# A change to a kernel

A Trainium2 kernel in raw Bass. Each change is traced through the code before it is run; then its result is given, and at the end why.

## The inputs

From the reference program:

~~~python
kernel_name = 'mk_gnn_resnorm_d4_gnn_r8_2075d3'
~~~

The reference program's inputs, by name, type and shape:

~~~text
x: float32 [12500, 32]
src: int32 [212500]
dst: int32 [212500]
edge_attr_32: float32 [212500, 32]
edge_weight: float32 [212500]
L0_gnn_weight: float32 [32, 32]
L1_gnn_W1: float32 [64, 32]
L1_gnn_b1: float32 [32]
L1_gnn_gamma1: float32 [32]
L1_gnn_beta1: float32 [32]
L1_gnn_W2: float32 [32, 32]
L1_gnn_b2: float32 [32]
L1_gnn_gamma2: float32 [32]
L1_gnn_beta2: float32 [32]
L2_gnn_W1: float32 [32, 64]
L2_gnn_b1: float32 [64]
L2_gnn_W2: float32 [64, 32]
L2_gnn_b2: float32 [32]
L3_gnn_lin0_w: float32 [32, 32]
L3_gnn_lin0_b: float32 [32]
L3_gnn_en1_w: float32 [128, 32]
L3_gnn_en1_b: float32 [128]
L3_gnn_en2_w: float32 [1024, 128]
L3_gnn_en2_b: float32 [1024]
L3_gnn_conv_bias: float32 [32]
L3_gnn_gru_wih: float32 [96, 32]
L3_gnn_gru_whh: float32 [96, 32]
L3_gnn_gru_bih: float32 [96]
L3_gnn_gru_bhh: float32 [96]
~~~

## The kernel

This version passes the check below. Parts that the changes do not touch are left out, as marked.

~~~python
from contextlib import ExitStack
import numpy as np
import concourse.bass as bass
from concourse import mybir
ALU = mybir.AluOpType
ACT = mybir.ActivationFunctionType
AX = mybir.AxisListType.X
F32 = mybir.dt.float32
BF16 = mybir.dt.bfloat16
I32 = mybir.dt.int32
P = 128
N = 12500
D = 32
# ... lines 14 to 21 left out
G = 16
NG = -(-((E + NB * (P - 1)) // P) // G)
# ... lines 24 to 42 left out
GD = G * D
def build(nc, a, out):
# ... lines 45 to 81 left out
    with top:
# ... lines 83 to 90 left out
        before = sb("before", [P, P])
# ... lines 92 to 150 left out
        with Phase('keys') as ph:
# ... lines 152 to 217 left out
            with nc.Block() as block:
                @block.vector
                def _(dve):
# ... lines 221 to 230 left out
                    def find(n, s):
                        cols = bass.ds(n * HG, HG)
                        wide = [P, HG, LO]
                        dve.tensor_tensor(hit_lo[s][:, :, :], iota_b16[:, None, 0:LO].broadcast_to(wide),
                                          lo16[1][:, cols][:, :, None].broadcast_to(wide), ALU.is_equal)
                        wide = [P, HG, NB]
                        for k in range(2):
                            ins = dve.tensor_tensor(hit_b[k][s][:, :, :], iota_b16[:, None, 0:NB].broadcast_to(wide),
                                                    bucket16[k][:, cols][:, :, None].broadcast_to(wide), ALU.is_equal)
# ... lines 240 to 330 left out
        def order(other, bucket_d, lo_d, recs, R, start, cols_of, blank_from):
# ... lines 332 to 335 left out
            with Phase('order_' + other) as ph:
# ... lines 337 to 363 left out
                with nc.Block() as block:
                    @block.sync
                    def _(sp):
# ... lines 367 to 369 left out
                        with sp.Fori(0, NCH // 2) as i:
                            for s in range(2):
# ... lines 372 to 374 left out
                                sp.dma_start(bk[s][0:K, :],
                                             chunk(bucket_d, c)[None, :].broadcast_to([K, CHUNK])).then_inc(keys_in[s], 16)
# ... lines 377 to 388 left out
                    def _(dve):
# ... lines 390 to 397 left out
                        with dve.Fori(0, NCH // 2) as i:
                            for s in range(2):
# ... lines 400 to 404 left out
                                for n in range(CHUNK // PIECE):
# ... lines 406 to 408 left out
                                    dve.tensor_tensor_scan(run[0:K, :], hit[0:K, cols],
                                                           p_zero[0:K, 0:1].broadcast_to([K, PIECE]), begin,
# ... lines 411 to 417 left out
                                dve.tensor_tensor(own[:, :, :], p_pos[:, :].rearrange("p (a t) -> p a t", t=CC),
                                                  turn16[:, :, None].broadcast_to([P, SPAN, CC]), ALU.mult)
# ... lines 420 to 439 left out
                    def _(act):
                        with act.Fori(0, NCH // 2) as i:
                            for s in range(2):
                                act.wait_ge(rec_in[s], i * 48 + 48)
                                ins = act.copy(rec[s][:, :, 0].bitcast(I32), far[s][:, :])
                                if R == SR:
                                    act.copy(rec[s][:, :, 2], wgt[s][:, :])
                                act.copy(rec[s][:, :, 1], lot[s][:, :]).then_inc(packed, 1)
# ... lines 448 to 487 left out
        def across(name, of, rows=P):
            size = of.shape[0]
            t = sb(name, [rows, size])
            weights.append((t, [(t[:, :], of[None, :].broadcast_to([rows, size]))]))
# ... lines 492 to 548 left out
        def per_bucket(t):
            return t[:, :, None].broadcast_to([LO, NB, D])
        def layer_norm(tag, y, to):
            with Phase(tag) as ph:
# ... lines 553 to 555 left out
                with nc.Block() as block:
# ... lines 557 to 570 left out
                    def _(act):
# ... lines 572 to 574 left out
                        act.activation(v[:, :], v[:, :], ACT.Sqrt, bias=eps_t[0:LO, :],
                                       scale=1.0 / D).then_inc(rooted, 1)
                ph.end()
        def node_products(tag, source, rhs, take):
            with Phase(tag) as ph:
# ... lines 580 to 583 left out
                with nc.Block() as block:
# ... lines 585 to 603 left out
                    def _(act):
                        for q in range(Q):
# ... lines 606 to 608 left out
                            act.copy(turned[q % 2][:, :], p_t[q % 2][:, 0:LO]).then_inc(c_ok, 1)
# ... lines 610 to 630 left out
        class EdgeNetwork:
            def __init__(self, ph):
# ... lines 633 to 641 left out
                self.parted, self.turned, self.copied, self.mapped, self.relued, self.fetched, self.storing = (
                    ph.sem(n) for n in ("parted", "turned", "copied", "mapped", "relued", "fetched", "storing"))
# ... lines 644 to 648 left out
            def start_act(self, act):
                act.sem_inc(self.copied, 2)
# ... lines 651 to 666 left out
            def part(self, dve, i, s):
                dve.wait_ge(self.rec_in[s], i * 16 + 16)
                dve.wait_ge(self.copied, i * 2 + (s + 1))
# ... lines 670 to 672 left out
            def turn(self, pe, i, s):
                g = i * 2 + s
                pe.wait_ge(self.parted, g + 3)
                pe.wait_ge(self.copied, g + 1)
# ... lines 677 to 679 left out
            def times(self, pe, i, s):
                g = i * 2 + s
                pe.wait_ge(self.copied, g + 3)
# ... lines 683 to 686 left out
            def copy(self, act, i, s):
                g = i * 2 + s
                act.wait_ge(self.turned, g + 1)
                act.wait_ge(self.mapped, g * 4 + 4)
                act.copy(self.attr_t[s][:, :], self.p_t[s][:, :]).then_inc(self.copied, 1)
# ... lines 692 to 790 left out
        with Phase("l0") as ph:
            SETS, SPAN = NBUF, 2 * NBUF
            TURNS = NG // SPAN
# ... lines 794 to 796 left out
            xg = [ph.sb(f"xg{r}", [P, G, D]) for r in range(SETS)]
# ... lines 798 to 805 left out
            with nc.Block() as block:
# ... lines 807 to 831 left out
                def _(act):
                    def clear(s):
                        act.copy(p_sum[s][0:LO, :], blank[:, :]).then_inc(cleared, 1)
# ... lines 835 to 838 left out
                    with act.Fori(0, NG // 2) as i:
                        for s in range(2):
                            net.copy(act, i, s)
# ... lines 842 to 845 left out
                def _(pool):
                    with pool.Fori(0, NG // SETS) as i:
                        for r in range(SETS):
# ... lines 849 to 851 left out
                            for j in range(G):
                                pool.indirect_dma_start(
                                    xg[r][:, j, :], None, table[:, :],
                                    bass.IndirectOffsetOnAxis(ap=mt[r][:, j, 0:1].bitcast(I32), axis=0)).then_inc(rows_in[r], 16)
                @block.vector
                def _(dve):
# ... lines 858 to 881 left out
                    dve.tensor_tensor(window[:, :].rearrange("o (m r) -> o m r", r=G), by_group,
                                      by_group[:, :, 0:1].broadcast_to([1, NG, G]), ALU.subtract).then_inc(windowed, 1)
# ... lines 884 to 894 left out
                def _(pe):
                    def step(i, n):
# ... lines 897 to 902 left out
                        for j in range(G):
                            at = pe.snap(row_regs[j], min_val=0, max_val=(G - 1) * D)
                            ins = pe.matmul(p_sum[s][0:LO, bass.ds(at, D)], hit[r][:, j, :], xg[r][:, j, :],
# ... lines 906 to 914 left out
        with Phase("pairs") as ph:
# ... lines 916 to 931 left out
            meta_in, made, rowed, spread, turned, copied, found, looked, kept, stored = (ph.sem(n) for n in (
                "meta_in", "made", "rowed", "spread", "turned", "copied", "found", "looked", "kept", "stored"))
# ... lines 934 to 937 left out
            with nc.Block() as block:
# ... lines 939 to 981 left out
                def _(act):
                    for c in range(TC):
                        act.wait_ge(turned, c + 1)
                        act.copy(place_t[:, c * P:(c + 1) * P], p_b[c % 2][:, 0:P]).then_inc(copied, 1)
                @block.tensor
                def _(pe):
# ... lines 988 to 992 left out
                    for c in range(TC):
                        if c >= 2:
                            pe.wait_ge(copied, c - 1)
                        pe.transpose(p_b[c % 2][:, 0:P], meta[:, c * P:(c + 1) * P, 1], ident[:, :]).then_inc(turned, 1)
                    pe.wait_ge(copied, TC)
# ... lines 998 to 1028 left out
        with Phase("l1a") as ph:
            SETS, SPAN = NBUF, 2 * NBUF
            TURNS = NG // SPAN
            mt = [ph.sb(f"mt{r}", [P, G, SR]) for r in range(SETS)]
            xg = [ph.sb(f"xg{r}", [P, GD]) for r in range(SETS)]
# ... lines 1034 to 1042 left out
            hits, turned, copied, near, ready, squared, tallied, begun = (ph.sem(n) for n in (
                "hits", "turned", "copied", "near", "ready", "squared", "tallied", "begun"))
            PARTS = G // 4
            AHEAD_F = SETS - 1
            with nc.Block() as block:
# ... lines 1048 to 1060 left out
                def _(pool):
                    pool.sem_inc(ready, SETS)
                    with pool.Fori(0, NG // SETS) as i:
                        for r in range(SETS):
# ... lines 1065 to 1067 left out
                            for j in range(G):
                                pool.indirect_dma_start(
                                    xg[r][:, j * D:(j + 1) * D], None, table[:, :],
                                    bass.IndirectOffsetOnAxis(ap=mt[r][:, j, 0:1].bitcast(I32), axis=0)).then_inc(rows_in[r], 16)
                @block.scalar
                def _(act):
                    def copies(g):
                        for k in range(PARTS):
                            act.wait_ge(turned, (g + SETS) * PARTS + (k + 1))
                            act.wait_ge(near, g * PARTS + (k + 1))
                            act.copy(hit_t[k % 2][:, :], p_t[k % 2][0:LO, :]).then_inc(copied, 1)
# ... lines 1079 to 1083 left out
                    act.sem_inc(copied, 2)
# ... lines 1085 to 1094 left out
                def _(pe):
                    pe.sem_inc(near, 2)
                    pe.sem_inc(turned, SETS * PARTS)
                    with pe.Fori(0, TURNS) as i:
                        for n in range(SPAN):
# ... lines 1100 to 1104 left out
                            def turn(k):
                                pe.wait_ge(copied, g * PARTS + (k + 1))
# ... lines 1107 to 1111 left out
                            for k in range(PARTS):
                                if k + 1 < PARTS:
                                    turn(k + 1)
                                pe.wait_ge(copied, g * PARTS + (k + 3))
# ... lines 1116 to 1122 left out
                def _(dve):
                    def find(g, i, r):
                        dve.wait_ge(meta_in[r], i * 16 + 16)
                        dve.wait_ge(turned, (g + 1) * PARTS)
# ... lines 1127 to 1129 left out
                    def join(g, i, r, s, kept):
                        dve.wait_ge(near, g * PARTS + (PARTS + 2))
                        dve.wait_ge(rows_in[r], i * (16 * G) + 16 * G)
                        dve.wait_ge(stored[s], kept)
                        dve.tensor_tensor(h[s][:, :], p_h[s][:, :], xg[r][:, :], ALU.add).then_inc(ready, 1)
# ... lines 1135 to 1163 left out
        def norm_terms(dve, s, q, g, be, b, mean, var, root, rooted, scale, shift, varied):
# ... lines 1165 to 1176 left out
            dve.tensor_tensor(scale, g, var, ALU.mult)
            dve.tensor_tensor(mean, b, mean, ALU.subtract)
            dve.drain()
            dve.tensor_tensor(shift, scale, mean, ALU.mult)
# ... lines 1181 to 1212 left out
        with Phase("l1b") as ph:
            RING, TURNS = 4, NG // 4
            LAST = NG - 4 * TURNS
            mt = [ph.sb(f"mt{r}", [P, G, SR]) for r in range(RING)]
            h = [ph.sb(f"h{r}", [P, GD]) for r in range(RING)]
# ... lines 1218 to 1223 left out
            in_ = [ph.sem(f"in_{r}") for r in range(RING)]
# ... lines 1225 to 1227 left out
            with nc.Block() as block:
                @block.sync
                def _(sp):
# ... lines 1231 to 1237 left out
                    with sp.Fori(0, TURNS) as i:
                        for r in range(RING):
# ... lines 1240 to 1243 left out
                def _(pe):
# ... lines 1245 to 1259 left out
                    pe.sem_inc(turned, RING)
                    turn(0, 0)
                    with pe.Fori(0, TURNS) as i:
                        for r in range(RING):
                            turn(i + (r + 1) // RING, (r + 1) % RING)
# ... lines 1265 to 1270 left out
                def _(act):
                    def relu(i, r):
                        s, g = r % 2, i * 4 + r
                        act.wait_ge(turned, g + (RING + 1))
                        act.wait_ge(tallied, g + 1)
                        act.activation(act_t[s][:, :], p_t[s][:, :], ACT.Relu, bias=shift1[:, :],
                                       scale=scale1[:, :]).then_inc(relued, 1)
# ... lines 1278 to 1285 left out
                    with act.Fori(0, TURNS) as i:
                        for r in range(RING):
                            relu(i + (r + 1) // RING, (r + 1) % RING)
# ... lines 1289 to 1294 left out
                def _(dve):
# ... lines 1296 to 1298 left out
                    def join(i, r, again=True, next_to=True):
                        s, g = r % 2, i * 4 + r
                        dve.wait_ge(masked, g + (RING + 1))
# ... lines 1302 to 1304 left out
                        dve.tensor_tensor(h2[s][:, :].rearrange("p (t f) -> p t f", f=D),
                                          p_h[s][:, :].rearrange("p (t f) -> p t f", f=D),
                                          real[s][:, :, None].broadcast_to([P, G, D]), ALU.mult).then_inc(ready, 1)
                        if next_to:
                            mask(i + (r + 1) // RING, (r + 1) % RING)
# ... lines 1310 to 1316 left out
                    dve.sem_inc(masked, RING)
                    mask(0, 0)
                    for r in range(RING):
                        join(0, r, again=r >= 2)
                    with dve.Fori(1, TURNS) as i:
                        for r in range(RING):
# ... lines 1323 to 1352 left out
        with Phase("l1c") as ph:
# ... lines 1354 to 1360 left out
            with nc.Block() as block:
# ... lines 1362 to 1377 left out
                def _(dve):
                    wide, spread = [P, G, D], [P, G, LO]
                    dve.memset(p_acc[:, :], 0.0).then_inc(cleared, 1)
                    with dve.Fori(0, NG // SETS) as i:
                        for r in range(SETS):
                            dve.wait_ge(in_[r], i * 32 + 32)
                            v = h[r][:, :].rearrange("p (t f) -> p t f", f=D)
                            dve.tensor_tensor(v, v, scale2[:, None, :].broadcast_to(wide), ALU.mult)
                            dve.tensor_tensor(hit[r][:, :, :], iota_lo[:, None, :].broadcast_to(spread),
                                              mt[r][:, :, 1:2].broadcast_to(spread), ALU.is_equal).then_inc(hits, 1)
                            dve.drain()
                            dve.tensor_tensor(v, v, shift2[:, None, :].broadcast_to(wide), ALU.add).then_inc(moved, 1)
# ... lines 1390 to 1450 left out
        with Phase("l2w") as ph:
# ... lines 1452 to 1457 left out
            with nc.Block() as block:
# ... lines 1459 to 1484 left out
                def _(act):
                    for n in range(Q + 1):
                        if n < Q:
# ... lines 1488 to 1490 left out
                            act.copy(turned[n % 2][:, :], p_t[n % 2][:, 0:LO]).then_inc(c_ok, 1)
# ... lines 1492 to 1511 left out
        with nc.Block() as block:
            @block.vector
            def _(dve):
                dve.tensor_tensor(f3(V), f3(ACC), b22r[0:LO, None, :].broadcast_to([LO, NB, D]), ALU.add)
                dve.drain()
                dve.tensor_scalar(V[:, :], V[:, :], 0.0, None, ALU.max)
        residual("l2n", V)
        room = sb("room", [P, max(RB * G * D, 2 * W)])
        STATE = room[0:LO, 0:2 * W].rearrange("l (b f) -> l b f", f=2 * D)
        slots = room[:, 0:RB * G * D]
        msg = slots.rearrange("p (t f) -> p t f", f=D)
        state_t = sb("state_t", [P, Q * LO])
        none = sb("none", [LO, G * D])
        window_d = off_s
        with nc.Block() as block:
            @block.vector
            def _(dve):
                dve.memset(none[:, :], 0.0)
        def first_state(dve, q, p):
            return dve.tensor_tensor(f3(V)[:, 4 * q:4 * q + 4, :], p[0].rearrange("l (b f) -> l b f", f=D),
                                     lin0b[0:LO, None, :].broadcast_to([LO, 4, D]), ALU.add)
        node_products("l3i", X, [lin0], first_state)
        with nc.Block() as block:
            @block.vector
            def _(dve):
                dve.tensor_scalar(V[:, :], V[:, :], 0.0, None, ALU.max)
                by_group = off_d[:, :].rearrange("o (m r) -> o m r", r=G)
                dve.tensor_tensor(window_d[:, :].rearrange("o (m r) -> o m r", r=G), by_group,
                                  by_group[:, :, 0:1].broadcast_to([1, PG, G]), ALU.subtract)
        class StateProducts:
            def __init__(self, ph):
                self.p_t = ph.ps("sp_t", [P, 512])
                self.p_b = ph.ps("sp_b", [P, 512])
                self.t_ok, self.c_ok, self.b_ok, self.taken, self.stored = (
                    ph.sem(n) for n in ("st_ok", "sc_ok", "sb_ok", "staken", "sstored"))
            def turn(self, pe, q):
                if q >= 1:
                    pe.wait_ge(self.c_ok, q)
                pe.transpose(self.p_t[:, 0:LO], V[:, q * P:(q + 1) * P], ident[0:LO, 0:LO]).then_inc(self.t_ok, 1)
            def copy(self, act, q):
                act.wait_ge(self.t_ok, q + 1)
                act.copy(STATE[:, 4 * q:4 * q + 4, 0:D], f3(V)[:, 4 * q:4 * q + 4, :])
                act.copy(state_t[:, q * LO:(q + 1) * LO], self.p_t[:, 0:LO]).then_inc(self.c_ok, 1)
            def times(self, pe, q):
                pe.wait_ge(self.c_ok, q + 1)
                if q >= 1:
                    pe.wait_ge(self.taken, q)
                pe.matmul(self.p_b[0:LO, 0:P], state_t[:, q * LO:(q + 1) * LO], en2b[:, :],
                          start=True, stop=True).then_inc(self.b_ok, 1)
            def take(self, dve, q):
                dve.wait_ge(self.b_ok, q + 1)
                dve.tensor_copy(STATE[:, 4 * q:4 * q + 4, D:2 * D],
                                self.p_b[0:LO, 0:P].rearrange("l (b f) -> l b f", f=D)).then_inc(self.taken, 1)
            def store(self, sp):
                rows = wide_table[0:N, :].rearrange("(l b) f -> l b f", b=NB)
                for q in range(Q):
                    sp.wait_ge(self.taken, q + 1)
                    sp.dma_start(rows[:, 4 * q:4 * q + 4, :], STATE[:, 4 * q:4 * q + 4, :]).then_inc(self.stored, 16)
                sp.wait_ge(self.stored, 16 * Q)
        with Phase("l3s") as ph:
            products = StateProducts(ph)
            with nc.Block() as block:
                @block.sync
                def _(sp):
                    products.store(sp)
                @block.tensor
                def _(pe):
                    products.turn(pe, 0)
                    for q in range(Q):
                        if q + 1 < Q:
                            products.turn(pe, q + 1)
                        products.times(pe, q)
                @block.scalar
                def _(act):
                    for q in range(Q):
                        products.copy(act, q)
                @block.vector
                def _(dve):
                    for q in range(Q):
                        products.take(dve, q)
                    for _ in range(PLACE):
                        dve.drain()
            ph.end()
        with nc.Fori(0, STEPS) as step:
# ... lines 1596 to 1602 stand in the diff
                hid = [ph.sb(f"hid{s}", [P, G * P]) for s in range(2)]
                xg = [ph.sb(f"xg{s}", [P, G, 3 * D]) for s in range(2)]
                apart = [ph.sb(f"apart{s}", [P, G, LO]) for s in range(2)]
                prod = [ph.sb(f"prod{r}", [P, D, D + 1]) for r in range(RING)]
                rest = [ph.sb(f"rest{r}", [P, REST]) for r in range(RING)]
                p_w = [ph.ps(f"p_w{s}", [P, HD]) for s in range(2)]
                p_sum = [ph.ps(f"p_sum{s}", [P, G * D]) for s in range(2)]
                meta_in = [ph.sem(f"meta_in{s}") for s in range(2)]
                lo_in = [ph.sem(f"lo_in{s}") for s in range(2)]
                hid_in = [ph.sem(f"hid_in{s}") for s in range(2)]
                rows_in = [ph.sem(f"rows_in{s}") for s in range(2)]
                distances, hits, mats, used, copied, pooled, msgs, joined, biased, summed, added, cleared, begun = (ph.sem(n) for n in (
                    "distances", "hits", "mats", "used", "copied", "pooled", "msgs", "joined", "biased",
                    "summed", "added", "cleared", "begun"))
# ... lines 1617 to 1627 stand in the diff
                        def fetch(g, s, first=False):
                            if not first:
                                sp.wait_ge(joined, g * PARTS + 1)
                                sp.sem_inc(begun, 1)
                            sp.dma_start(mt[s][:, :, :], dst_meta[:, bass.ds(g * G, G), :]).then_inc(meta_in[s], 16)
                        def fetch_lo(g, s):
                            sp.wait_ge(summed, g * G + 1)
                            sp.sem_inc(begun, 1)
                            sp.dma_start(lo[s][:, :], pair_lo[:, bass.ds(g * G, G)]).then_inc(lo_in[s], 16)
                        def fetch_hid(g, s):
                            sp.wait_ge(mats, g * G + G)
                            sp.sem_inc(begun, 1)
                            sp.dma_start(hid[s][:, :], hid_t[:, bass.ds(g * (G * P), G * P)]).then_inc(hid_in[s], 16)
                        fetch(0, 0, first=True)
                        fetch_hid(0, 0)
                        fetch(1, 1, first=True)
                        fetch_lo(0, 0)
                        fetch_hid(1, 1)
                        with sp.Fori(1, TG // 2) as i:
                            for s in range(2):
                                g = i * 2 + s
                                fetch(g, s)
                                fetch_lo(i * 2 + (s - 1), 1 - s)
                                fetch_hid(g, s)
                        fetch_lo(TG - 1, 1)
                        with sp.Fori(TG // 2, PG // 2) as i:
                            for s in range(2):
                                fetch_lo(i * 2 + s, s)
                    @block.gpsimd
                    def _(pool):
                        def gather(i, s, j):
                            g = i * 2 + s
                            if j == 0:
                                pool.wait_ge(meta_in[s], i * 16 + 16)
                            if j % (G // PARTS) == 0:
                                pool.wait_ge(joined, g * PARTS + (j // (G // PARTS) + 1))
                                pool.sem_inc(begun, 1)
                            pool.indirect_dma_start(
                                xg[s][:, j, 0:2 * D], None, wide_table[:, :],
                                bass.IndirectOffsetOnAxis(ap=mt[s][:, j, 0:1].bitcast(I32), axis=0)).then_inc(rows_in[s], 16)
# ... lines 1668 to 1674 stand in the diff
                            for j in range(G):
                                times(i, s, j)
                                if j + EARLY < G:
                                    if left >= 1:
                                        gather(i + s, 1 - s, j + EARLY)
                                elif left >= 2:
                                    gather(i + 1, s, j + EARLY - G)
                        pool.sem_inc(pooled, POOLED)
                        for j in range(G):
                            gather(0, 0, j)
                        for j in range(EARLY):
                            gather(0, 1, j)
                        with pool.Fori(0, TG // 2 - 1) as i:
                            group(i, 0)
                            group(i, 1)
                        group(TG // 2 - 1, 0, left=1)
                        group(TG // 2 - 1, 1, left=0)
                    @block.scalar
                    def _(act):
                        def distance(i, s, j):
                            g = i * 2 + s
                            if j == 0:
                                act.wait_ge(lo_in[s], i * 16 + 16)
                            act.wait_ge(summed, g * G + (j + 1))
                            act.activation(apart[s][:, j, :], iota_lo[:, :], ACT.Abs, scale=-1.0,
                                           bias=lo[s][:, j:j + 1]).then_inc(distances, 1)
                            if j % 4 == 3:
                                act.wait_ge(distances, g * G + (j + 1))
                                quarter = apart[s][:, j - 3:j + 1, :]
                                act.activation(quarter, quarter, ACT.Relu, scale=-1.0, bias=ones[:, 0:1]).then_inc(hits, 1)
                        def copy(i, s, j):
                            t = (i * 2 + s) * G + j
                            act.wait_ge(mats, t + (MATS + 1))
# ... lines 1708 to 1714 stand in the diff
                        def bias(i, s, j):
# ... lines 1716 to 1721 stand in the diff
                            act.wait_ge(msgs, g * G + ((q + 1) * n + MSGS))
                            at = act.snap(ring_regs[s], min_val=0, max_val=(RB - 1) * G)
                            act.copy(msg[:, bass.ds(at + q * n, n), :],
                                     xg[s][:, q * n:(q + 1) * n, 2 * D:3 * D]).then_inc(joined, 1)
                        def group(i, s, first=False):
                            g = i * 2 + s
                            act.load([ring_regs[s]], block_at[0:1, bass.ds(g, 1)])
                            for j in range(G):
                                copy(i, s, j)
                                bias(i, s, j)
                                distance(i, s, j)
                                if j == 0 and not first:
                                    keep(g - 1, 1 - s, 2)
                                elif j == 4 and not first:
                                    keep(g - 1, 1 - s, 3)
                                elif j == 8:
                                    keep(g, s, 0)
                                elif j == 12:
                                    keep(g, s, 1)
# ... lines 1741 to 1746 stand in the diff
                            group(i, 0)
                            group(i, 1)
                        keep(TG - 1, 1, 2)
                        keep(TG - 1, 1, 3)
                        with act.Fori(TG // 2, PG // 2) as i:
                            for s in range(2):
                                clear(i * 2 + s, s)
                                for j in range(G):
                                    distance(i, s, j)
                    @block.tensor
                    def _(pe):
# ... lines 1758 to 1763 stand in the diff
                            ins.then_inc(mats, 1)
                        def sum_up(i, s, j, tail=False):
                            g = i * 2 + s
                            if j == 0:
                                pe.load(slot_regs, slot_d[0:1, bass.ds(g * G, G)])
                                pe.load(row_regs, window_d[0:1, bass.ds(g * G, G)])
                                pe.wait_ge(hits, g * 4 + 4)
                                pe.wait_ge(joined, (TG * PARTS if tail else g * PARTS + PARTS) + JOINED)
                                pe.wait_ge(cleared, g + 1)
                            at = pe.snap(row_regs[j], min_val=0, max_val=(G - 1) * D)
                            of = pe.snap(slot_regs[j], min_val=0, max_val=(RB * G - 1) * D)
                            pe.matmul(p_sum[s][0:LO, bass.ds(at, D)], apart[s][:, j, :], slots[:, bass.ds(of, D)],
                                      start=False, stop=True, skip_group_check=True).then_inc(summed, 1)
                        def group(i, s, older=True, newer=True):
                            pe.wait_ge(hid_in[s], i * 16 + 16)
                            for j in range(G):
                                matrices(i, s, j)
                                if j >= LATER:
                                    if newer:
                                        sum_up(i + (s - 1), 1 - s, j - LATER)
                                elif older:
                                    sum_up(i - 1, s, G - LATER + j)
                        pe.sem_inc(summed, SUMMED)
                        pe.sem_inc(mats, MATS)
                        group(0, 0, older=False, newer=False)
                        group(0, 1, older=False)
                        with pe.Fori(1, TG // 2) as i:
                            group(i, 0)
                            group(i, 1)
                        for j in range(G - LATER, G):
                            sum_up(TG // 2 - 1, 0, j)
                        for j in range(G):
                            sum_up(TG // 2 - 1, 1, j)
                        with pe.Fori(TG // 2, PG // 2) as i:
                            for s in range(2):
                                for j in range(G):
                                    sum_up(i, s, j, tail=True)
                    @block.vector
                    def _(dve):
                        def add(g, s):
                            at = dve.snap(add_regs[0], min_val=0, max_val=W - D)
                            to = acc_room[0:LO, bass.ds(at, G * D)]
                            dve.wait_ge(summed, g * G + (G + SUMMED))
                            dve.wait_ge(added, g + ADDED)
                            dve.tensor_tensor(to, to, p_sum[s][0:LO, :], ALU.add).then_inc(added, 1)
                        def reduce(g, s, j):
# ... lines 1810 to 1816 stand in the diff
                            g = i * 2 + s
                            if adds:
                                dve.load([add_regs[0]], off_d[0:1, bass.ds((g - 2) * G, 1)])
                            dve.wait_ge(rows_in[s], i * (16 * G) + 16 * G)
# ... lines 1821 to 1830 stand in the diff
                                if j >= LATE:
                                    reduce(g, s, j - LATE)
                                elif not first:
                                    reduce(g - 1, 1 - s, G - LATE + j)
                        dve.memset(acc_room[:, :], 0.0)
                        dve.drain().then_inc(used, USED)
                        dve.sem_inc(msgs, MSGS)
                        dve.sem_inc(added, ADDED)
                        group(0, 0, first=True, adds=False)
                        group(0, 1, adds=False)
                        with dve.Fori(1, TG // 2) as i:
                            group(i, 0)
                            group(i, 1)
                        for j in range(G - LATE, G):
                            reduce(TG - 1, 1, j)
                        with dve.Fori(TG // 2 - 1, PG // 2) as i:
                            for s in range(2):
                                dve.load([add_regs[0]], off_d[0:1, bass.ds((i * 2 + s) * G, 1)])
                                add(i * 2 + s, s)
                ph.end()
            with Phase("l3g") as ph:
                products = StateProducts(ph)
                m_t = [ph.sb(f"m_t{s}", [P, LO]) for s in range(2)]
                gate = [ph.sb(f"gate{s}", [LO, 2 * P]) for s in range(2)]
                new = [ph.sb(f"new{s}", [LO, 4, D]) for s in range(2)]
                diff = [ph.sb(f"diff{s}", [LO, 4, D]) for s in range(2)]
                p_t = [ph.ps(f"p_t{s}", [P, 512]) for s in range(2)]
                p_g = [ph.ps(f"p_g{s}", [P, 512]) for s in range(2)]
                t_ok, m_ok, g_ok, s_ok, n_in, n_ok, h_ok = (ph.sem(n) for n in (
                    "t_ok", "m_ok", "g_ok", "s_ok", "n_in", "n_ok", "h_ok"))
                def part(q, k):
                    return p_g[q % 2][0:LO, k * P:(k + 1) * P].rearrange("l (b f) -> l b f", b=4)
                with nc.Block() as block:
                    @block.sync
                    def _(sp):
                        products.store(sp)
                    @block.tensor
                    def _(pe):
                        for n in range(Q + 4):
                            if n < Q:
                                if n >= 2:
                                    pe.wait_ge(m_ok, n - 1)
                                pe.transpose(p_t[n % 2][:, 0:LO], ACC[:, n * P:(n + 1) * P],
                                             ident[0:LO, 0:LO]).then_inc(t_ok, 1)
                            if 1 <= n <= Q:
                                q = n - 1
                                if q >= 2:
                                    pe.wait_ge(n_in, q - 1)
                                to = p_g[q % 2][0:LO, :]
                                pe.matmul(to, ones[0:2, 0:LO], gbias[:, :], start=True, stop=False)
                                h = state_t[:, q * LO:(q + 1) * LO]
                                pe.matmul(to[:, 0:2 * P], h, whh[:, 0:2 * P], start=False, stop=False,
                                          skip_group_check=True)
                                pe.matmul(to[:, 3 * P:4 * P], h, whh[:, 2 * P:3 * P], start=False, stop=False,
                                          skip_group_check=True)
                                pe.wait_ge(m_ok, q + 1)
                                pe.matmul(to, m_t[q % 2][:, :], wih[:, :], start=False, stop=True).then_inc(g_ok, 1)
                            if 3 <= n < Q + 3:
                                pe.wait_ge(h_ok, n - 2)
                                products.turn(pe, n - 3)
                            if n >= 4:
                                products.times(pe, n - 4)
                    @block.scalar
                    def _(act):
                        for n in range(Q + 3):
                            if n < Q:
                                act.wait_ge(t_ok, n + 1)
                                if n >= 2:
                                    act.wait_ge(g_ok, n - 1)
                                act.activation(m_t[n % 2][:, :], p_t[n % 2][:, 0:LO], ACT.Relu,
                                               bias=convb[:, :]).then_inc(m_ok, 1)
                            if 1 <= n <= Q:
                                q = n - 1
                                act.wait_ge(g_ok, q + 1)
                                if q >= 2:
                                    act.wait_ge(h_ok, q - 1)
                                act.activation(gate[q % 2][:, :], p_g[q % 2][0:LO, 0:2 * P], ACT.Sigmoid).then_inc(s_ok, 1)
                            if 2 <= n < Q + 2:
                                q = n - 2
                                act.wait_ge(n_in, q + 1)
                                act.activation(new[q % 2][:, :, :], new[q % 2][:, :, :], ACT.Tanh).then_inc(n_ok, 1)
                            if n >= 3:
                                products.copy(act, n - 3)
# ... lines 1914 to 1980 left out
~~~

## The check

Each version is built for the chip and then run in the instruction-level simulator with its race detector on. The run must end, and the outputs must be finite and agree with the reference within bounds. A version can fail by a data race, a semaphore race, a deadlock, NaN or inf, wrong values, a read of memory that it has not written, or a refusal by the build. The simulator fills memory that was never written with NaN and refuses most reads of bytes that still belong to an earlier tile.

## Change 1, to the kernel above

~~~diff
--- before.py
+++ after.py
@@ -1596,7 +1596,9 @@
             with Phase("l3m") as ph:
                 HD = D * D
                 OWN = 22
-                REST = HD - OWN * D
+                OTHERS = 2
+                IN = D - OTHERS
+                REST = (D - OWN) * IN
                 RING = 4
                 mt = [ph.sb(f"mt{s}", [P, G, 2]) for s in range(2)]
                 lo = [ph.sb(f"lo{s}", [P, G]) for s in range(2)]
@@ -1617,11 +1619,11 @@
                 LATE, LATER = 2, 8
                 EARLY = 4
                 PARTS = 4
-                MATS, USED, POOLED, MSGS, SUMMED, ADDED, JOINED = 2 * G, 2, RING, RING, 2 * G, 2, 2 * PARTS
+                MATS, USED, POOLED, MSGS, SUMMED, ADDED, JOINED, BIASED = 2 * G, 2, RING, RING, 2 * G, 2, 2 * PARTS, 2
                 def o_i(t):
                     return t.rearrange("p (o i) -> p o i", i=D)
                 def state_of(s, j, n):
-                    return xg[s][:, j, None, 0:D].broadcast_to([P, n, D])
+                    return xg[s][:, j, None, 0:IN].broadcast_to([P, n, IN])
                 with nc.Block() as block:
                     @block.sync
                     def _(sp):
@@ -1668,7 +1670,8 @@
                         def times(i, s, j):
                             t = (i * 2 + s) * G + j
                             pool.wait_ge(copied, t + 1)
-                            pool.tensor_tensor(prod[j % RING][:, OWN:D, 0:D], o_i(rest[j % RING][:, :]),
+                            pool.tensor_tensor(prod[j % RING][:, OWN:D, 0:IN],
+                                               rest[j % RING][:, :].rearrange("p (o i) -> p o i", i=IN),
                                                state_of(s, j, D - OWN), ALU.mult).then_inc(pooled, 1)
                         def group(i, s, left=2):
                             pool.wait_ge(rows_in[s], i * (16 * G) + 16 * G)
@@ -1708,7 +1711,8 @@
                             act.wait_ge(pooled, t + 1)
                             act.sem_inc(begun, 1)
                             act.wait_ge(msgs, t + 1)
-                            act.copy(rest[j % RING][:, :], p_w[j % 2][:, OWN * D:HD]).then_inc(copied, 1)
+                            act.copy(rest[j % RING][:, :].rearrange("p (o i) -> p o i", i=IN),
+                                     o_i(p_w[j % 2][:, OWN * D:HD])[:, :, 0:IN]).then_inc(copied, 1)
                         def clear(g, s):
                             act.wait_ge(added, g + 1)
                             act.copy(p_sum[s][0:LO, :], none[:, :]).then_inc(cleared, 1)
@@ -1716,6 +1720,9 @@
                             t = (i * 2 + s) * G + j
                             if j == 0:
                                 act.wait_ge(rows_in[s], i * (16 * G) + 16 * G)
+                            for k in range(IN, D):
+                                act.activation(prod[j % RING][:, :, k:k + 1], o_i(p_w[j % 2][:, :])[:, :, k:k + 1],
+                                               ACT.Copy, scale=xg[s][:, j, k:k + 1])
                             act.copy(prod[j % RING][:, :, D:D + 1], xg[s][:, j, D:2 * D, None]).then_inc(biased, 1)
                         def keep(g, s, q):
                             n = G // PARTS
@@ -1741,6 +1748,7 @@
                                 elif j == 13:
                                     clear(g, s)
                         act.sem_inc(joined, JOINED)
+                        act.sem_inc(biased, BIASED)
                         group(0, 0, first=True)
                         group(0, 1)
                         with act.Fori(1, TG // 2) as i:
@@ -1758,6 +1766,7 @@
                         def matrices(i, s, j):
                             t = (i * 2 + s) * G + j
                             pe.wait_ge(used, t + 1)
+                            pe.wait_ge(biased, t + 1)
                             for c in range(2):
                                 ins = pe.matmul(p_w[j % 2][:, c * 512:(c + 1) * 512], hid[s][:, j * P:(j + 1) * P],
                                                 en2[:, c * 512:(c + 1) * 512], start=True, stop=True)
@@ -1810,7 +1819,7 @@
                             t = g * G + j
                             dve.wait_ge(used, t + (USED + 1))
                             dve.wait_ge(pooled, t + (POOLED + 1))
-                            dve.wait_ge(biased, t + 1)
+                            dve.wait_ge(biased, t + (BIASED + 1))
                             dve.tensor_reduce(xg[s][:, j, 2 * D:3 * D], prod[j % RING][:, :, :], AX,
                                               ALU.add).then_inc(msgs, 1)
                         def group(i, s, first=False, adds=True):
@@ -1821,10 +1830,10 @@
                             for j in range(G):
                                 dve.wait_ge(mats, g * G + (j + 1 + MATS))
                                 dve.wait_ge(msgs, g * G + (j + 1))
-                                dve.tensor_tensor(prod[j % RING][:, 0:D // 2, 0:D], o_i(p_w[j % 2][:, 0:512]),
+                                dve.tensor_tensor(prod[j % RING][:, 0:D // 2, 0:IN], o_i(p_w[j % 2][:, 0:512])[:, :, 0:IN],
                                                   state_of(s, j, D // 2), ALU.mult)
                                 dve.wait_ge(copied, g * G + (j + 1))
-                                dve.tensor_tensor(prod[j % RING][:, D // 2:OWN, 0:D], o_i(p_w[j % 2][:, 512:OWN * D]),
+                                dve.tensor_tensor(prod[j % RING][:, D // 2:OWN, 0:IN], o_i(p_w[j % 2][:, 512:OWN * D])[:, :, 0:IN],
                                                   state_of(s, j, OWN - D // 2), ALU.mult).then_inc(used, 1)
                                 if adds and j == 10:
                                     add(g - 2, s)
~~~

### Trace

1. Hunks in order.
 - Sizes: `OTHERS = 2`, `IN = 30`, `REST = (32 - 22) * 30 = 300` in place of 320. `rest[r]` shrinks.
 - `BIASED = 2` is new. `state_of` covers 30 columns of `xg` instead of 32.
 - Pool `times`: writes `prod[...][:, 22:32, 0:30]` from a 10 x 30 view of `rest`.
 - ACT `copy`: reads a 10 x 30 window of `p_w[j % 2][:, 704:1024]`.
 - ACT `bias`: two new activations read columns 30 and 31 of all 32 rows of `p_w[j % 2]`, scaled by `xg[s][:, j, k:k+1]`, and write `prod[..., k:k+1]`.
 - `act.sem_inc(biased, BIASED)` at the start.
 - PE `matrices`: new wait on `biased`. DVE `reduce`: its `biased` wait is offset by 2.
 - DVE `group`: both products read and write 30 columns.

2. Shapes and space. `rest` holds 300 fp32 values, viewed as 10 x 30. The copy's input is `o_i` of 320 columns, 10 x 32, cut to 10 x 30, so the shapes agree. Pool gets 10 x 30 three times. DVE's first product is 16 x 30 three times, and the second is rows 16 to 21, 6 x 30. The new activations have output [P, 32, 1] and input [P, 32, 1], with a [P, 1] scale. Each `rest` buffer loses 80 bytes per partition, so space only falls.

3. Does every element of `prod` have a writer before `reduce`? Rows 0 to 15 and 16 to 21, columns 0 to 29, come from DVE. Rows 22 to 31, columns 0 to 29, come from Pool. Columns 30 and 31 of all rows come from the new activations, and column 32 from the old `act.copy`. Together these are 32 x 33. The arithmetic is unchanged, because column k of row o is still w[o, k] times state[k].

4. Are columns 30 and 31 landed when `reduce` reads? Only the last ACT instruction increments `biased`; the two activations stand before it. ScalarE's queue is strict FIFO in the Trainium skill's PSUM page, and a semaphore attached to an engine instruction fires on completion. `dve.wait_ge(biased, t + (BIASED + 1))` is t + 3; after the seed of 2 it needs t + 1 `bias` completions, so `bias` 0 to t. For t = 0 that is 3, met by the seed and `bias` 0. The offset agrees with the seed.

5. Can the new activations overwrite a `prod` slot still being reduced? `copy` for the same t stands ahead on ACT with `act.wait_ge(msgs, t + 1)`. With `MSGS = RING = 4`, at t = 4 this needs 5, which is one reduction, number 0, the last user of slot 0. The line closes the reuse.

6. Is the scale operand there, and safe afterwards? At j = 0 `act.wait_ge(rows_in[s], i * 256 + 256)` covers all 16 gathers of the group. The next gather into the same rows waits on `joined`, raised by `keep` after `msgs` for those rows, and each of those reductions waited for `biased`. That chain holds the bytes.

7. Is a bank of `p_w` rewritten by PE while the activations read it? `matrices` for t writes `p_w[t % 2]`, last read by `bias` t - 2. `pe.wait_ge(biased, t + 1)` with the seed 2 demands t - 1 completions. At t = 0 it asks 1 and at t = 1 it asks 2, both met by the seed; at t = 2 it asks 3, which is `bias` 0 done. At the last trip, t = 16 * TG - 1, it asks 16 * TG, so `bias` up to t - 2. PE against ACT is ordered.

8. Does that new wait close a cycle? `bias` t - 2 stands behind `copy` t - 2, which needs `mats` for t - 2 only, `pooled` for t - 6 and `msgs` for t - 6. `distance` t - 2 needs the sum of t - 34, while PE issues the sum of t - 24 right after `matrices` t. `keep(g - 1, 1 - s, 3)` at j = 4 needs reductions of the previous group, which DVE issues by j = 1. `clear` at j = 13 needs `add(g - 2)` at DVE's j = 10, and that needs sums PE issued by j = 7 of the same group. None depends on a `matrices` beyond t - 1, so no cycle appears.

9. Who else touches `p_w[j % 2]` while the activations read it? Each `p_w` is 1024 fp32 columns, 4 KiB, two PSUM banks: columns 0:512 in one and 512:1024 in the other. In the version before, ACT read 704:1024, the second bank alone. DVE's first product read 0:512, the first bank alone, and its second product, on 512:704, sat behind `dve.wait_ge(copied, g * G + (j + 1))`. That wait kept the ACT read and the DVE read of the second bank apart.

10. The new activation's input `o_i(p_w[j % 2][:, :])[:, :, k:k+1]` has offsets k, k + 32, up to k + 992. Offsets 30 to 510 are in the first bank and 542 to 1022 in the second. It therefore reads both banks on all 128 partitions.

11. Trip t = 0 by hand. `mats` reaches 33. ACT passes `mats`, `pooled`, `msgs` and starts `copy` on the second bank. DVE passes `mats` 33 and `msgs` 1 and starts the first product on the first bank. `copy` completes and raises `copied` to 1. ACT's next instructions are the two activations, whose only explicit wait is `rows_in[0]` at 256, already satisfied because DVE's group waits on the same value. DVE, on `copied` 1, starts the second product on the second bank, 512:704. So the activations and DVE's products can read the same banks together.

12. Is there an order by another route? From DVE to ACT the signals are `used`, `msgs` and `added`. ACT never waits on `used`. `msgs` at t + 1 speaks of reduction t - 4, issued by DVE at iteration t - 2. `added` is per group. From ACT to DVE, `copied` is raised before the activations, and `biased` is awaited only in `reduce`, two iterations later. Nothing orders the pair in either direction. A middle trip, t = 40, is the same: `copied` 41 releases DVE's read and precedes both activations on ACT.

13. Does a read beside a read matter? The bytes are unharmed in the ordinary sense, and DVE's 0:30 columns are disjoint from 30 and 31. But the Trainium skill's PSUM page says that two engines on one bank and quadrant at once raise `PSUM_COLLISION`, ScalarE read with VectorE read included and disjoint columns too, and that the readers mostly get wrong data. The suspicion stands.

14. Remaining engine rules. ScalarE may read PSUM at fp32 with a stride, and a [P, 1] pointer scale is a regular ACTIVATE operand. The Trainium skill does not say that the Copy function refuses a scale. Pool's multiply in `times` still reads only `rest` and `xg`, both SBUF.

15. Weighing. The counts, slots, shapes and reuse hold. The fault is the new ACT read of both banks of `p_w[j % 2]` with no order against DVE's two products, met on the first slice and likely on every slice, since `copied` releases both sides at the same moment. The expected failure is a PSUM bank conflict. The remaining doubt is whether the detector counts two reads; the `copied` wait that kept them apart before suggests that it does.

Verdict before the run: it fails with a data race (chance of passing: 17 in 100).

### Result

The version failed with a data race.

~~~text
PsumBankConflict: PSUM bank conflict (core 0): DVE READ(l3m_p_w0) and the earlier Activation READ(l3m_p_w0) both use PSUM bank 0, partitions 0-31, and nothing orders them: the earlier instruction is Activation instruction #2442 and engine DVE is only synchronized with Activation instructions through #2439.
Prior Instruction I-20148 : ACT Activation out=[dt.float32@l3m_prod0_set+31:[[1056, 128], [33, 32]]] in=[dt.float32@l3m_p_w0_set+31:[[1024, 128], [32, 32]], 0, dt.float32@l3m_xg0_set+31:[[1536, 128], [1, 1]], 0] func=ActivationFunctionType.Copy 
Current Instruction I-23063 : DVE TensorTensor wait:S[l3m_msgs]>=1 out=[dt.float32@l3m_prod0_set:[[1056, 128], [33, 16], [1, 30]]] in=[dt.float32@l3m_p_w0_set:[[1024, 128], [32, 16], [1, 30]], dt.float32@l3m_xg0_set:[[1536, 128], [0, 16], [1, 30]]] op=AluOpType.mult 
~~~

## Trying a fix

Step 12 already found this: the message's Activation #2442 reads column 31 of l3m_p_w0, and DVE's first product reads bank 0 with nothing ordering them. `bias` must wait for both DVE products of its slice, which `used` at t + 3 counts.

~~~diff
--- before.py
+++ after.py
@@ -1721,4 +1721,5 @@
                             if j == 0:
                                 act.wait_ge(rows_in[s], i * (16 * G) + 16 * G)
+                            act.wait_ge(used, t + (USED + 1))
                             for k in range(IN, D):
                                 act.activation(prod[j % RING][:, :, k:k + 1], o_i(p_w[j % 2][:, :])[:, :, k:k + 1],
~~~

`used` at t + 3, less the seed of 2, means slice t's second product is done, and the first stands before it. DVE's next reads of that tile follow `mats` t + 2, which waits for `bias` t. The new risk is a cycle, but slice t's products need only `copied` t and reduction t - 4, both ahead of `bias` t. `add` at j = 10 needs matrices only to j = 7. A second hidden fault is the main doubt. Chance of passing: 88 in 100.

The patched version passed the check.

The run confirms that one wait on `used` orders both banks' reads and closes no cycle; the patched version was not run on a chip. It cures the fault and keeps the change, giving up the overlap of the two activations with the same slice's products. The forecast's "need only `copied` t and reduction t - 4" is false: those products also wait for `mats` and `rows_in`, and queue behind reduction t - 3.

## Why change 1 failed

The rule is the one that step 13 cites: two engines on one bank and quadrant must be ordered, reads against reads and disjoint columns included. Before the change the ACT read stayed in the second bank, and `copied` ordered it before DVE's 512:704. A chip would be harmed when the reads overlap in time: status 1004 and mostly wrong data for the colliding readers.

The trace in hindsight. The forecast was right. Steps 10 to 13 decided it.

Step 15 is false in "`copied` releases both sides at the same moment": `copied` gates only the second product. The activations follow the copy on ACT's own queue, and the reported first product waits on `mats` and `msgs`.

The result settles step 15's doubt whether the detector counts two reads. Step 11's other pair, activations against the second product, is likewise unordered in the code but is not the reported one; the patched version orders both.

The counts in steps 4 to 8 hold on recount. The patched version keeps the change's waits on `biased` and ran to the end, which bears out step 8's finding of no cycle.

To carry over. When a change adds an access to PSUM, list every bank and 32-partition quadrant that it touches, strides included. Then find an order, in either direction and by a wait or a chain of waits, against each access that another engine makes to the same bank and quadrant, even when both only read and the columns are disjoint.
